# A change to a kernel

A Trainium2 kernel in raw Bass. Each change is traced through the code before it is run; then its result is given, and at the end why.

## The inputs

The reference program's inputs, by name, type and shape:

~~~text
L0_attn_x: float32 [1, 1024, 256]
L0_attn_Wq: float32 [16, 256, 16]
L0_attn_bq: float32 [16, 16]
L0_attn_Wk: float32 [16, 256, 16]
L0_attn_bk: float32 [16, 16]
L0_attn_Wv: float32 [16, 256, 16]
L0_attn_bv: float32 [16, 16]
L0_attn_Wo: float32 [256, 256]
L0_attn_bo: float32 [256]
L0_ffn_router_w: float32 [32, 256]
L0_ffn_router_b: float32 [32]
L0_ffn_gate_w: float32 [32, 192, 256]
L0_ffn_up_w: float32 [32, 192, 256]
L0_ffn_down_w: float32 [32, 256, 192]
L0_ffn_shared_gate_w: float32 [192, 256]
L0_ffn_shared_up_w: float32 [192, 256]
L0_ffn_shared_down_w: float32 [256, 192]
L1_attn_wq: float32 [256, 256]
L1_attn_wk: float32 [256, 256]
L1_attn_wv: float32 [256, 256]
L1_attn_wo: float32 [256, 256]
L1_ffn_w_norm: float32 [256]
L1_ffn_w_router: float32 [256, 32]
L1_ffn_w_gate: float32 [32, 256, 176]
L1_ffn_w_up: float32 [32, 256, 176]
L1_ffn_w_down: float32 [32, 176, 256]
L1_ffn_sw_gate: float32 [256, 704]
L1_ffn_sw_up: float32 [256, 704]
L1_ffn_sw_down: float32 [704, 256]
L1_ffn_w_shared_gate: float32 [256, 1]
~~~

## The kernel

This version passes the check below. Parts that the changes do not touch are left out, as marked.

~~~python
import numpy as np
import concourse.bass as bass
from concourse import mybir
from contextlib import ExitStack
F32 = mybir.dt.float32
BF16 = mybir.dt.bfloat16
I32 = mybir.dt.int32
U32 = mybir.dt.uint32
ALU = mybir.AluOpType
ACT = mybir.ActivationFunctionType
AX = mybir.AxisListType
P = 128
T = 1024
NT = T // P
D = 256
KD = D // P
H = 16
DH = D // H
HG = 4
NG = H // HG
CH = 512
NC = T // CH
TPC = CH // P
E = 32
K = 4
# ... lines 26 to 29 left out
SKIP = float(1 << 20)
CAP = 128
# ... lines 32 to 35 left out
KQ = NPROD * DH
NSH = 2
KX = KQ + NSH
# ... lines 39 to 41 left out
HALF = P // 2
FULL = 1
SFULL = tuple(w // P for w in SHARED)
UPC = 2 * FULL + 1
EW = KD * UPC * P + D
TILES = (64, 32)
# ... lines 48 to 53 stand in the diff
TOKEN_AT = D + 2 * K
W = TOKEN_AT + 1
def exp_steps():
    return [(c, b) for c in range(NC) for b in range(TPC * (c + 1))]
# ... lines 58 to 68 left out
MAX_UNITS = max_units()
NMAX = len(MAX_UNITS)
RB = 3
# ... lines 72 to 95 left out
UNIT_NO = {x: n for n, x in enumerate(UNITS)}
EMPTIED = [sum(y[0] != "rows" for y in UNITS[:n + 1]) for n in range(len(UNITS))]
ROWS_DONE = [sum(y[0] == "rows" for y in UNITS[:n + 1]) for n in range(len(UNITS))]
DIAGONAL = [b >= TPC * c for c, b in STEPS]
# ... lines 100 to 111 stand in the diff
    def step(self, ins):
        self.n += 1
        ins.then_inc(self.sem, 1)
    def wait(self, back=0):
        self.eng.wait_ge(self.sem, self.n - back)
    def link(self, ins):
        self.step(ins)
        self.wait()
def build(nc, a, out):
    ctx = ExitStack()
    with ctx:
        sems = {}
        def S(name):
            if name not in sems:
                sems[name] = ctx.enter_context(nc.semaphore(name))
            return sems[name]
# ... lines 128 to 135 left out
        def sb(name, shape, dt=F32):
            return ctx.enter_context(nc.sbuf_tensor(name, shape, dt))
# ... lines 138 to 140 left out
        xres = sb("xres", [P, NT, D])
        xn = sb("xn", [P, NT, W])
        xT = sb("xT", [P, KD, T])
# ... lines 144 to 147 left out
        before = sb("before", [P, P], BF16)
        ones = sb("ones", [P, P], BF16)
        stats = sb("stats", [P, NT, 6])
        mv = sb("mv", [P, NT, 2])
        rstd = sb("rstd", [P, NT])
# ... lines 153 to 164 left out
        V = sb("V", [P, NT, H, 32])
        w_sgu = sb("w_sgu", [P, KD, 2 * SHARED[1]])
        w_sdn = sb("w_sdn", [P, SFULL[1] + 1, D])
        w_rt = sb("w_rt", [P, KD, E + 1])
        b_rt = sb("b_rt", [P, E])
        w_nm = sb("w_nm", [P, D])
        QA = sb("QA", [P, H, T], BF16)
        KA = sb("KA", [P, H, T], BF16)
        X = sb("X", [P, 10240])
# ... lines 174 to 194 left out
        onehot = X[:, 8192:9216].rearrange("p (t k e) -> p t k e", t=NT, k=K)
        prod = X[:, 9216:10240].rearrange("p (t k e) -> p t k e", t=NT, k=K)
# ... lines 197 to 199 left out
        own_first = sb("own_first", [P, RING])
        pause = sb("pause", [P, RING])
        own = sb("own", [P, RING])
        mine = sb("mine", [P, RING, K])
        egate = sb("egate", [P, RING])
# ... lines 205 to 211 stand in the diff
        tix = sb("tix", [P, NT, 8], U32)
        tixf = sb("tixf", [P, NT, K])
        picked = sb("picked", [P, NT, E], BF16)
        gate = sb("gate", [P, NT, K])
# ... lines 216 to 226 stand in the diff
        texp = X[0:1, 0:TILES[0]]
        texp_i = sb("texp_i", [1, TILES[0]], I32)
        tmap = X[0:1, 1024:1024 + TILES[0] * E]
        ps = ctx.enter_context(nc.psum_tensor("ps", [P, 8, CH], F32))
        block = ctx.enter_context(nc.Block())
        @block.sync
        def _(sp):
# ... lines 234 to 242 left out
            def row_of(dst, name, sem):
                n = dst.shape[1]
                sp.dma_start(dst[:, :], a[name].rearrange("(o n) -> o n", o=1).broadcast_to([P, n])).then_inc(sem, 16)
# ... lines 246 to 266 left out
            for L in range(2):
# ... lines 268 to 326 left out
                    sp.wait_ge(S("tile_expert"), 1)
# ... lines 328 to 337 left out
                for n in range(NC):
                    for x, dst in enumerate((shout, sum_odd)):
                        sp.dma_start(dst[:, n * TPC:(n + 1) * TPC, :],
                                     acc[L][x][n * CH:(n + 1) * CH, :].rearrange("(t p) d -> p t d", p=P))\
                          .then_inc(S(f"sums_in{L}_{n}"), 16)
                if L == 0:
                    expert_constants(1)
            for n in range(NC):
                sp.wait_ge(S("final"), TPC * (n + 1))
                sp.dma_start(out.rearrange("(t p) d -> p t d", p=P)[:, n * TPC:(n + 1) * TPC, :],
                             xres[:, n * TPC:(n + 1) * TPC, :]).then_inc(S("out"), 16)
            sp.wait_ge(S("out"), 16 * NC)
        @block.gpsimd
        def _(pool):
            ch = Chain(pool, S("pool_own"))
            ch.step(pool.memset(empty[:, 0:TOKEN_AT], 0.0))
            ch.step(pool.iota(empty[:, TOKEN_AT:W].bitcast(I32), pattern=[[0, 1]], base=T, channel_multiplier=1))
            for i in range(NT):
                ch.step(pool.iota(xn[:, i, TOKEN_AT:W].bitcast(I32), pattern=[[0, 1]], base=i * P, channel_multiplier=1))
            ch.step(pool.iota(own_first[:, :], pattern=[[P, RING]], base=0, channel_multiplier=1,
                              allow_small_or_imprecise_dtypes=True))
            for t in (identf, identb, mask_q):
# ... lines 360 to 366 stand in the diff
                              allow_small_or_imprecise_dtypes=True))
            ch.step(pool.iota(lev[:, :], pattern=[[P, NT]], base=0, channel_multiplier=0,
                              allow_small_or_imprecise_dtypes=True))
            ch.wait()
            pool.memset(empty[:, 0:1], 0.0).then_inc(S("empty"), 1)
            for t in (identf, identb):
                ch.step(pool.affine_select(out=t[:, :], in_=t[:, :], compare_op=ALU.not_equal, fill=1.0,
                                           base=0, pattern=[[-1, P]], channel_multiplier=1))
            ch.step(pool.affine_select(out=mask_q[:, :], in_=mask_q[:, :], compare_op=ALU.is_ge, fill=-BIG,
# ... lines 376 to 383 stand in the diff
            for L in range(2):
                if L == 1:
                    pool.wait_ge(S("e_down"), TILES[0])
                    pool.wait_ge(S("e_seen"), TILES[0])
                pool.memset(KA[ONES_AT:KX, :, :], 1.0).then_inc(S(f"k_ones{L}"), 1)
                pool.wait_ge(S(f"k_ones{L}"), 1)
                for m in range(KD):
                    if L == 1:
                        if m == 0:
                            pool.wait_ge(S("rope"), 32)
                        for j in range(2):
                            n = 2 * m + j
                            pool.wait_ge(S(f"qk_sb{L}"), (n + 1) * NC)
# ... lines 397 to 408 left out
                for st in range(NG * NSTEP):
# ... lines 410 to 412 left out
                    off = b * P - c * CH
                    block_p = probs[:, st % PB, :, off:off + P]
                    pool.wait_ge(S(f"exp{L}"), 2 * st + 2)
# ... lines 416 to 423 stand in the diff
                            out=slot_rows[L], out_offset=bass.IndirectOffsetOnAxis(ap=slot_i[:, n:n + 1], axis=0),
                            in_=xn[:, i, :], in_offset=None, bounds_check=TILES[L] * P - 1, oob_is_err=False)\
                            .then_inc(S(f"scattered{L}"), 16)
                def add_rows(blk, r):
                    i = blk * RING + r
                    pool.wait_ge(S("e_sb"), E0[L] + i + 1)
                    pool.tensor_tensor(pause[:, r:r + 1], empty[:, 0:1], empty[:, 1:2], ALU.add).then_inc(S("e_seen"), 1)
                    pool.wait_ge(S(f"acc_start{L}"), 16 * 3)
                    pool.indirect_dma_start(
                        out=acc[L][r % 2], out_offset=bass.IndirectOffsetOnAxis(ap=token[:, r:r + 1], axis=0),
                        in_=erows[:, r % 2, :], in_offset=None,
                        compute_op=ALU.add).then_inc(S(f"added_{r % 2}"), 16)
                for r in range(RING):
                    add_rows(0, r)
                with pool.Fori(1, TILES[L] // RING) as blk:
                    for r in range(RING):
                        add_rows(blk, r)
# ... lines 441 to 446 stand in the diff
                    for k in range(KD):
# ... lines 448 to 464 stand in the diff
                                mm = pe.matmul(ps[:, 4 + u % 4, :], w_qkv[:, j, k, m * P:(m + 1) * P],
                                               xT[:, k, n * CH:(n + 1) * CH], start=(k == 0), stop=(k == KD - 1))
                            mm.then_inc(S(f"qk_ps{L}"), 1)
# ... lines 468 to 470 left out
                for i in range(NT):
                    pe.wait_ge(S(f"qk_sb{L}"), 5 + i // 2)
                    dst = ps[:, 4 + i // 2, i % 2 * D:(i % 2 + 1) * D]
                    for k in range(KD):
                        mm = pe.matmul(dst, xT[:, k, i * P:(i + 1) * P], w_qkv[:, 2, k, :],
                                       start=(k == 0), stop=(k == KD - 1 and L == 1))
                    if L == 0:
                        mm = pe.matmul(dst, ones_row[:, :], bias_v[0:1, :], start=False, stop=True)
                    mm.then_inc(S(f"v_ps{L}"), 1)
                def unit(x):
# ... lines 481 to 487 left out
                    if x[0] == "max":
                        _, g, u = x
                        _, i, h0, nh, s0, w = MAX_UNITS[u]
                        for j in range(nh):
                            h = HG * g + h0 + j
                            diag = s0 + w == (i + 1) * P
                            mm = pe.matmul(ps[:, bank, j * w:(j + 1) * w], QA[0:KQ, h, i * P:(i + 1) * P],
                                           KA[0:KQ, h, s0:s0 + w], start=True, stop=not diag)
                            if diag:
                                mm = pe.matmul(ps[:, bank, (j + 1) * w - P:(j + 1) * w], identb[:, :], mask_q[:, :],
# ... lines 498 to 511 left out
                def scores(st, p):
# ... lines 513 to 519 left out
                    for x in range(2):
                        h = HG * g + 2 * p + x
                        mm = pe.matmul(ps[:, 4 + 2 * p + x, off:CH], KA[0:KX, h, b * P:(b + 1) * P],
                                       QA[0:KX, h, c * CH + off:(c + 1) * CH], start=True, stop=True)
                    mm.then_inc(S(f"sc{L}"), 1)
                def weigh(st):
# ... lines 526 to 534 left out
                    for x in range(HG):
                        mm = pe.matmul(ps[32 * x:32 * x + 32, RB, off:CH], V[:, b, HG * g + x, :],
                                       probs[:, st % PB, x, off:CH], start=(b == 0), stop=(b == TPC * (c + 1) - 1))
                    mm.then_inc(S(f"pv{L}"), 1)
                for x in SCHEDULE:
                    if x[0] == "max" and x[2] == 0:
                        pe.wait_ge(S(f"qa_rows{L}_{x[1]}"), 16 * (len(Q_PARTS) + len(K_PARTS)))
# ... lines 542 to 552 left out
                transposes(f"y{L}", y, [units_out] * NC)
                pe.wait_ge(S(f"w_o{L}"), 16)
                pe.wait_ge(S(f"exp{L}"), 2 * NSTEP * NG)
# ... lines 556 to 562 stand in the diff
                                       start=(k == 0), stop=(k == KD - 1 and L == 1))
# ... lines 564 to 579 stand in the diff
                def shared_up(u):
                    n, j = divmod(u, nsc)
                    if u >= 2:
                        pe.wait_ge(S(f"s_act{L}"), u - 1)
                    for x in range(2 if j < SFULL[L] else 1):
                        col = (x * SFULL[L] + j if j < SFULL[L] else 2 * SFULL[L]) * P
                        for k in range(KD):
                            mm = pe.matmul(ps[:, 2 * (u % 2) + x, :], w_sgu[:, k, col:col + P],
# ... lines 588 to 603 stand in the diff
                for i in range(NT):
                    pe.wait_ge(S(f"s_act{L}"), nsc * (i // TPC + 1))
                    if i >= 2:
                        pe.wait_ge(S(f"sh_sb{L}"), i - 1)
                    for j in range(nsc):
                        rows_j = P if j < SFULL[L] else srest
                        mm = pe.matmul(ps[:, 6 + i % 2, 0:D], actv[0:rows_j, j, i * P:(i + 1) * P],
                                       w_sdn[0:rows_j, j, :], start=(j == 0), stop=(j == nsc - 1))
                    mm.then_inc(S(f"sh_down{L}"), 1)
                def e_transpose(blk, r, first):
# ... lines 614 to 617 left out
                    for k in range(KD):
                        mm = pe.transpose(ps[:, r % 2, k * P:(k + 1) * P], rows[:, r, k * P:(k + 1) * P], identf[:, :])
                    mm.then_inc(S("e_tr"), 1)
                def e_up(blk, r, first):
# ... lines 622 to 626 left out
                    for m in range(UPC):
                        for k in range(KD):
                            col = (k * UPC + m) * P
                            mm = pe.matmul(ps[:, 2 + r % 2, m * P:(m + 1) * P], w_ex[:, r, col:col + P],
                                           rowsT[:, r % 2, k, :], start=(k == 0), stop=(k == KD - 1))
                    mm.then_inc(S("e_up"), 1)
                def e_down(blk, r, first):
# ... lines 634 to 640 left out
                    mm = pe.matmul(ps[:, 4 + r % 2, 0:D], eact[0:erest, r % 2, P:2 * P], w_rest[0:erest, r, :],
                                   start=False, stop=True)
                    mm.then_inc(S("e_down"), 1)
                def e_block(blk, first, last):
                    for r in range(RING):
                        if not (last and r == RING - 1):
                            e_transpose(blk + (r + 1) // RING, (r + 1) % RING, first and r + 1 < RING)
# ... lines 648 to 654 stand in the diff
                e_transpose(0, 0, True)
                e_block(0, True, False)
                with pe.Fori(1, TILES[L] // RING - 1) as blk:
                    e_block(blk, False, False)
                e_block(TILES[L] // RING - 1, False, True)
                e_down(TILES[L] // RING - 1, RING - 1, False)
        @block.scalar
# ... lines 662 to 677 stand in the diff
                xT_copy(f"a{L}")
                if L == 0:
                    act.wait_ge(S("bias_qkv"), 32)
                if L == 1:
                    act.wait_ge(S("summed0"), NC)
                for m in range(KD):
                    for j in range(2):
                        for n in range(NC):
# ... lines 686 to 691 left out
                            else:
                                nc.scalar.activation(dst, ps[:, 4 + u % 4, :], ACT.Copy).then_inc(S(f"qk_sb{L}"), 1)
# ... lines 694 to 720 left out
                def pv_copy(n):
# ... lines 722 to 725 left out
                    nc.scalar.activation(pv_sb[:, n % 2, :], ps[:, RB, :], ACT.Copy).then_inc(S(f"pv_sb{L}"), 1)
                for x in SCHEDULE:
                    if x[0] == "score":
                        exps(*x[1:])
                    elif x[0] == "rows":
                        _, g, c = x
# ... lines 732 to 734 left out
                        nc.scalar.activation(mT[:, c * CH:(c + 1) * CH], ps[0:NSH * HG, UNIT_NO[x] % RB, :],
                                             ACT.Copy).then_inc(S(f"maxT{L}"), 1)
                    elif x[0] == "weigh":
                        g, s = divmod(x[1], NSTEP)
                        if s in (TPC - 1, NSTEP - 1):
                            pv_copy(NC * g + (s == NSTEP - 1))
                xT_copy(f"y{L}")
                act.wait_ge(S("scaled"), SCALED[f"output{L}"])
# ... lines 743 to 754 stand in the diff
                    nc.scalar.activation(sgate[:, :], lg[:, :, E], ACT.Tanh, scale=0.5).then_inc(S("sgate"), 1)
                for u in range(nsc * NC):
                    act.wait_ge(S(f"s_gu{L}"), u + 1)
                    if u >= 2:
                        act.wait_ge(S(f"s_act{L}"), u - 1)
                    if u % nsc < SFULL[L]:
                        ins = nc.scalar.activation(ssilu[:, u % 2, :], ps[:, 2 * (u % 2), :], ACT.Silu)
                    else:
                        ins = nc.scalar.activation(ssilu[HALF:HALF + srest, u % 2, :], ps[0:srest, 2 * (u % 2), :],
                                                   ACT.Silu)
                    ins.then_inc(S(f"s_silu{L}"), 1)
                if L == 0:
                    for i in range(NT):
                        act.wait_ge(S("sh_down0"), i + 1)
                        nc.scalar.activation(shout[:, i, :], ps[:, 6 + i % 2, 0:D], ACT.Copy).then_inc(S("sh_sb0"), 1)
# ... lines 770 to 798 left out
                    act.wait_ge(S("tile_expert"), 1)
# ... lines 800 to 810 left out
        def _(dve):
            ch = Chain(dve, S("dve_own"))
            v = nc.vector
            def inv_sqrt(dst, src, eps, t0, t1):
                y, half, sq = dst[:, t0:t1], rs_half[:, t0:t1], rs_sq[:, t0:t1]
# ... lines 816 to 822 left out
            def scales(t0, t1):
# ... lines 824 to 826 left out
                ch.wait()
# ... lines 828 to 830 left out
            def add_normed(stage, src, last=False):
                for i in range(NT):
                    dve.wait_ge(S("normed"), NORMED[stage] + i + 1)
                    ins = v.tensor_tensor(xres[:, i, :], xres[:, i, :], src[:, i, :], ALU.add)
                    if last:
                        ins.then_inc(S("final"), 1)
                        continue
                    ch.step(ins)
                    if i >= 1:
                        ch.wait(back=1 if i == 1 else 2)
                        ch.step(v.bn_stats(stats[:, i - 1, :], xres[:, i - 1, :]))
                if not last:
# ... lines 843 to 848 stand in the diff
                    dve.wait_ge(S(f"x_in{n}"), 16)
# ... lines 850 to 855 stand in the diff
                        q = qkf[:, j, m, :]
                        dve.wait_ge(S(f"qk_sb{L}"), (n + 1) * NC)
                        if n == 0:
# ... lines 859 to 863 left out
                        v.tensor_tensor(q, by_cos[:, j, :], swapped[:, j, :], ALU.add).then_inc(S("roped"), 1)
# ... lines 865 to 868 left out
                for x in UNITS:
# ... lines 870 to 873 left out
                    if x[0] == "max":
                        _, g, u = x
                        part, i, h0, nh, _, w = MAX_UNITS[u]
# ... lines 877 to 879 left out
                        if u == NMAX - 1:
# ... lines 881 to 884 left out
                            v.scalar_tensor_tensor(nb[:, :, 1, :], mx[:, 1, :, :], -1.0, nb[:, :, 0, :],
                                                   ALU.mult, ALU.subtract).then_inc(S(f"neg_max{L}"), 1)
                    else:
                        g, c = divmod(x[1], NC)
                        t = ps[:, n % RB, :].rearrange("p (i h d) -> p i h d", i=TPC, h=HG)
                        ch.link(v.reciprocal(rden[:, c, :, :], t[:, :, :, DH]))
                        v.tensor_tensor(
                            y[:, TPC * c:TPC * (c + 1), HG * DH * g:HG * DH * (g + 1)].rearrange(
                                "p i (h d) -> p i h d", h=HG),
# ... lines 894 to 904 stand in the diff
                    ch.link(v.tensor_tensor(msq[:, :], msq[:, :], mv[:, :, 1], ALU.mult))
                    inv_sqrt(msq, msq[:, :], RMS_EPS, 0, NT)
                    for i in range(NT):
# ... lines 908 to 999 stand in the diff
                        ins = v.tensor_tensor(actv[:, j, n * CH:(n + 1) * CH], ps[:, 2 * (u % 2) + 1, :],
                                              ssilu[:, u % 2, :], ALU.mult)
                    else:
                        up = slice(HALF, HALF + srest)
# ... lines 1004 to 1009 stand in the diff
                        v.scalar_tensor_tensor(shout[:, i, :], ps[:, 6 + i % 2, 0:D], sgate[:, i:i + 1], hb[:, i, :],
                                               ALU.mult, ALU.add).then_inc(S("sh_sb1"), 1)
                def e_pick(blk, r, first):
# ... lines 1013 to 1017 left out
                    v.scalar_tensor_tensor(mine[:, r, :], rows[:, r, SLOTS_AT:GATES_AT], own[:, r:r + 1],
                                           rows[:, r, GATES_AT:TOKEN_AT], ALU.is_equal, ALU.mult).then_inc(S("e_pick"), 1)
                    v.tensor_copy(token[:, r:r + 1], rows[:, r, TOKEN_AT:W].bitcast(I32)).then_inc(S("e_pick"), 1)
                def e_gate(blk, r):
                    i = blk * RING + r
                    dve.wait_ge(S("e_pick"), 2 * (E0[L] + i) + 2)
                    v.tensor_reduce(egate[:, r:r + 1], mine[:, r, :], AX.X, ALU.add).then_inc(S("e_gate"), 1)
# ... lines 1025 to 1050 left out
                        v.tensor_scalar(own[:, :], own[:, :], float(RING * P), None, ALU.add).then_inc(S("own"), 1)
# ... lines 1052 to 1087 left out
        fill = [(0, 0)] * (gate.ndim - 1) + [(0, HALF - (gate.shape[-1] - n))]
        both = np.concatenate([gate[..., :n], upw[..., :n], np.pad(gate[..., n:], fill), np.pad(upw[..., n:], fill)],
                              axis=-1)
# ... lines 1091 to 1118 left out
~~~

## The check

Each version is built for the chip and then run in the instruction-level simulator with its race detector on. The run must end, and the outputs must be finite and agree with the reference within bounds. A version can fail by a data race, a semaphore race, a deadlock, NaN or inf, wrong values, a read of memory that it has not written, or a refusal by the build. The simulator fills memory that was never written with NaN and refuses most reads of bytes that still belong to an earlier tile.

## Change 1, to the kernel above

~~~diff
--- before.py
+++ after.py
@@ -48,6 +48,7 @@
 E0 = (0, TILES[0])
 R0 = (0, TILES[0] // 4)
 NR = (E, E + 1)
+SLOT_TILES = ((0, 2), (2, NT))
 RING = 4
 SLOTS_AT = D
 GATES_AT = D + K
@@ -100,12 +101,15 @@
 def masked_steps(st):
     g, s = divmod(st, NSTEP)
     return g * sum(DIAGONAL) + sum(DIAGONAL[:s + 1])
-NORMS = (("attention0a", TPC), ("attention0b", TPC), ("output0", NT), ("experts0", NT), ("sum0", NT),
-         ("attention1", NT), ("output1", NT), ("experts1", NT), ("sum1", NT))
+NORMS = (("attention0a", TPC), ("attention0b", TPC), ("output0", NT), ("experts0", TPC), ("sum0", NT),
+         ("attention1", TPC), ("output1", NT), ("experts1", NT), ("sum1", NT))
 SCALED = {name: n + 1 for n, (name, _) in enumerate(NORMS)}
 NORMED = {name: sum(t for _, t in NORMS[:n]) for n, (name, _) in enumerate(NORMS)}
 DVE_PARTS = ((0, 0), (0, 1))
 POOL_PARTS = ((1, 0), (1, 1))
+TURNS = tuple(f"{x}{L}" for L in range(2) for x in ("a", "y", "f"))
+def turned(tag):
+    return KD * TURNS.index(tag)
 class Chain:
     def __init__(self, eng, sem):
         self.eng, self.sem, self.n = eng, sem, 0
@@ -205,7 +209,8 @@
         token = sb("token", [P, RING], I32)
         iota_e = sb("iota_e", [P, E])
         iota_t = sb("iota_t", [1, TILES[0]])
-        lt_e = sb("lt_e", [P, E, E], BF16)
+        upto = sb("upto", [E, 2, E], BF16)
+        upto_n = sb("upto_n", [E, 2 * E], BF16)
         lev = sb("lev", [P, NT])
         lg = sb("lg", [P, NT, E + 1])
         top = sb("top", [P, NT, 8])
@@ -216,11 +221,11 @@
         gall = sb("gall", [P, NT, E])
         gsum = sb("gsum", [P, NT])
         sgate = sb("sgate", [P, NT])
-        cnt = sb("cnt", [P, E])
-        ntile = sb("ntile", [P, E])
+        cnt = sb("cnt", [E, 1])
+        levels = sb("levels", [E, NT])
+        ntile = sb("ntile", [E, 1])
         tbeg = sb("tbeg", [P, E])
-        tend = sb("tend", [P, E])
-        big1 = X[:, 0:E * E]
+        tend = sb("tend", [1, E])
         dest = sb("dest", [P, NT, E])
         slot = sb("slot", [P, NT, K])
         slot_i = sb("slot_i", [P, NT * K], I32)
@@ -360,7 +365,7 @@
                 ch.step(pool.memset(t[:, :], 0.0))
             for t in (before, ones, ones_row):
                 ch.step(pool.memset(t[:, :], 1.0))
-            ch.step(pool.memset(lt_e[:, :, :], 1.0))
+            ch.step(pool.memset(upto[:, :, :], 1.0))
             ch.step(pool.iota(iota_e[:, :], pattern=[[1, E]], base=0, channel_multiplier=0,
                               allow_small_or_imprecise_dtypes=True))
             ch.step(pool.iota(iota_t[:, :], pattern=[[1, TILES[0]]], base=0, channel_multiplier=0,
@@ -376,8 +381,9 @@
                                        base=0, pattern=[[-1, P]], channel_multiplier=1))
             ch.step(pool.affine_select(out=before[:, :], in_=before[:, :], compare_op=ALU.is_ge, fill=0.0,
                                        base=-1, pattern=[[1, P]], channel_multiplier=-1))
-            ch.step(pool.affine_select(out=lt_e[:, :, :], in_=lt_e[:, :, :], compare_op=ALU.is_ge, fill=0.0,
-                                       base=-1, pattern=[[1, E], [-1, E]], channel_multiplier=0))
+            for x in range(2):
+                ch.step(pool.affine_select(out=upto[:, x, :], in_=upto[:, x, :], compare_op=ALU.is_ge, fill=0.0,
+                                           base=x - 1, pattern=[[1, E]], channel_multiplier=-1))
             ch.wait()
             pool.memset(empty[:, 0:1], 0.0).then_inc(S("consts"), 1)
             pool.wait_ge(S("consts"), 1)
@@ -416,8 +422,10 @@
                     pool.affine_select(out=block_p, in_=block_p, compare_op=ALU.is_ge, fill=0.0, base=0,
                                        pattern=[[0, HG], [1, P]], channel_multiplier=-1).then_inc(S(f"masked{L}"), 1)
                 pool.wait_ge(S(f"slots_empty{L}"), 16 * TILES[L] // 8)
-                pool.wait_ge(S(f"slot_no{L}"), 1)
                 for i in range(NT):
+                    for c, (t0, _) in enumerate(SLOT_TILES):
+                        if i == t0:
+                            pool.wait_ge(S(f"slot_no{L}"), 2 * (c + 1))
                     for k in range(K):
                         n = i * K + k
                         pool.indirect_dma_start(
@@ -441,6 +449,8 @@
         @block.tensor
         def _(pe):
             pe.wait_ge(S("consts"), 1)
+            def turn_out(tag, n):
+                return S("xT_act" if n == 0 else "xT_dve"), turned(tag) + KD
             def transposes(tag, src, ready):
                 for n in range(NC):
                     pe.wait_ge(*ready[n])
@@ -448,17 +458,18 @@
                         for i in range(TPC):
                             mm = pe.transpose(ps[:, KD * n + k, i * P:(i + 1) * P],
                                               src[:, TPC * n + i, k * P:(k + 1) * P], identf[:, :])
-                        mm.then_inc(S(f"xTp_{tag}"), 1)
+                        mm.then_inc(S("turned"), 1)
             for L in range(2):
                 first = NORMED["attention0a" if L == 0 else "attention1"]
-                transposes(f"a{L}", xn, [(S("normed"), first + TPC * (n + 1)) for n in range(NC)])
+                transposes(f"a{L}", xn, [(S("normed"), first + TPC),
+                                         (S("normed"), first + NT) if L == 0 else (S("normed_dve"), NT)])
                 pe.wait_ge(S(f"w_qkv{L}"), 16)
                 u = 0
                 for m in range(KD):
                     for j in range(2):
                         for n in range(NC):
                             if m == 0:
-                                pe.wait_ge(S(f"xT_a{L}"), KD * (n + 1))
+                                pe.wait_ge(*turn_out(f"a{L}", n))
                             if u >= 4:
                                 pe.wait_ge(S(f"qk_sb{L}"), u - 3)
                             for k in range(KD):
@@ -556,7 +567,8 @@
                 if L == 0:
                     pe.wait_ge(S("bias_o"), 48)
                 for i in range(NT):
-                    pe.wait_ge(S(f"xT_y{L}"), KD * (i // TPC + 1))
+                    if i % TPC == 0:
+                        pe.wait_ge(*turn_out(f"y{L}", i // TPC))
                     dst = ps[:, 4 + i // 2, i % 2 * D:(i % 2 + 1) * D]
                     for k in range(KD):
                         mm = pe.matmul(dst, xT[:, k, i * P:(i + 1) * P], w_o[:, k, :],
@@ -564,16 +576,18 @@
                     if L == 0:
                         mm = pe.matmul(dst, ones_row[:, :], bias_o[0:1, :], start=False, stop=True)
                     mm.then_inc(S(f"attn_proj{L}"), 1)
-                xn_done = (S("normed"), NORMED["experts0"]) if L == 0 else (S("xn_f1"), 0)
-                transposes(f"f{L}", xn, [(xn_done[0], xn_done[1] + TPC * (n + 1)) for n in range(NC)])
+                transposes(f"f{L}", xn, [(S("normed"), NORMED["experts0"] + TPC), (S("normed_dve"), TPC)] if L == 0
+                           else [(S("xn_f1"), TPC), (S("xn_f1"), NT)])
                 pe.wait_ge(S(f"w_router{L}"), 16)
                 for i in range(NT):
                     if i % TPC == 0:
-                        pe.wait_ge(S(f"xT_f{L}"), KD * (i // TPC + 1))
+                        pe.wait_ge(*turn_out(f"f{L}", i // TPC))
                     for k in range(KD):
-                        mm = pe.matmul(ps[:, 4, i * NR[L]:(i + 1) * NR[L]], xT[:, k, i * P:(i + 1) * P],
-                                       w_rt[:, k, 0:NR[L]], start=(k == 0), stop=(k == KD - 1))
-                mm.then_inc(S(f"logits_ps{L}"), 1)
+                        mm = pe.matmul(ps[:, 4 + i // TPC, i % TPC * NR[L]:(i % TPC + 1) * NR[L]],
+                                       xT[:, k, i * P:(i + 1) * P], w_rt[:, k, 0:NR[L]],
+                                       start=(k == 0), stop=(k == KD - 1))
+                    if i % TPC == TPC - 1:
+                        mm.then_inc(S(f"logits_ps{L}"), 1)
                 pe.wait_ge(S(f"w_shared{L}"), 48)
                 srest, erest = SHARED[L] - SFULL[L] * P, INTER[L] - P
                 nsc = SFULL[L] + 1
@@ -588,16 +602,25 @@
                                            xT[:, k, n * CH:(n + 1) * CH], start=(k == 0), stop=(k == KD - 1))
                     mm.then_inc(S(f"s_gu{L}"), 1)
                 shared_up(0)
-                shared_up(1)
-                pe.wait_ge(S(f"picked{L}"), 1)
+                if L == 1:
+                    shared_up(1)
+                pe.wait_ge(S(f"picked{L}"), NC)
+                if L == 0:
+                    for j in range(NT):
+                        mm = pe.matmul(ps[0:E, 5, 0:1], picked[:, j, :], ones[:, 0:1], start=(j == 0), stop=(j == NT - 1))
+                    mm.then_inc(S("counts"), 1)
                 for i in range(NT):
                     for j in range(i + 1):
-                        mm = pe.matmul(ps[:, 5, i * E:(i + 1) * E], (ones if j < i else before)[:, :],
+                        mm = pe.matmul(ps[:, 4, i * E:(i + 1) * E], (ones if j < i else before)[:, :],
                                        picked[:, j, :], start=(j == 0), stop=(j == i))
-                for j in range(NT):
-                    mm = pe.matmul(ps[:, 5, NT * E:(NT + 1) * E], ones[:, :], picked[:, j, :],
-                                   start=(j == 0), stop=(j == NT - 1))
                 mm.then_inc(S(f"ranks{L}"), 1)
+                if L == 0:
+                    pe.wait_ge(S("upto_n"), 1)
+                    pe.matmul(ps[:, 5, E:3 * E], ones[0:E, :], upto_n[:, :], start=True, stop=True)\
+                      .then_inc(S("begins"), 1)
+                    shared_up(1)
+                for u in range(2, nsc * NC):
+                    shared_up(u)
                 for u in range(2, nsc * NC):
                     shared_up(u)
                 actv = acts[:, 0:nsc * T].rearrange("p (c t) -> p c t", c=nsc)
@@ -648,7 +671,6 @@
                         e_up(blk, r, first)
                         if not (first and r == 0):
                             e_down(blk + (-1 if r == 0 else 0), (r - 1) % RING, first)
-                pe.wait_ge(S(f"logits_sb{L}"), 1)
                 pe.wait_ge(S(f"dest_done{L}"), 1)
                 pe.wait_ge(S(f"s_act{L}"), nsc * NC)
                 pe.wait_ge(S(f"sh_sb{L}"), NT)
@@ -662,16 +684,13 @@
         def _(act):
             for L in range(2):
                 def xT_copy(tag):
-                    for n in range(NC):
-                        for k in range(KD):
-                            u = KD * n + k
-                            act.wait_ge(S(f"xTp_{tag}"), u + 1)
-                            nc.scalar.activation(xT[:, k, n * CH:(n + 1) * CH], ps[:, u, :], ACT.Copy)\
-                              .then_inc(S(f"xT_{tag}"), 1)
+                    for k in range(KD):
+                        act.wait_ge(S("turned"), NC * turned(tag) + k + 1)
+                        nc.scalar.activation(xT[:, k, 0:CH], ps[:, k, :], ACT.Copy).then_inc(S("xT_act"), 1)
                 def norm(i, dst, src):
                     nc.scalar.activation(dst, src, ACT.Identity, bias=shift[:, i:i + 1], scale=rstd[:, i:i + 1])\
                       .then_inc(S("normed"), 1)
-                for n in range(NC):
+                for n in range(NC if L == 0 else 1):
                     act.wait_ge(S("scaled"), SCALED["attention0a"] + n if L == 0 else SCALED["attention1"])
                     for i in range(TPC * n, TPC * (n + 1)):
                         norm(i, xn[:, i, 0:D], xres[:, i, :])
@@ -743,12 +762,12 @@
                 for i in range(NT):
                     norm(i, hb[:, i, :], ps[:, 4 + i // 2, i % 2 * D:(i % 2 + 1) * D])
                 act.wait_ge(S("scaled"), SCALED[f"experts{L}"])
-                for i in range(NT):
+                for i in range(TPC if L == 0 else NT):
                     norm(i, xn[:, i, 0:D] if L == 0 else hb[:, i, :], xres[:, i, :])
                 xT_copy(f"f{L}")
                 srest, erest = SHARED[L] - SFULL[L] * P, INTER[L] - P
                 nsc = SFULL[L] + 1
-                act.wait_ge(S(f"less_top{L}"), 1)
+                act.wait_ge(S(f"less_top{L}"), 1 + L)
                 nc.scalar.activation(gate[:, :, :], gate[:, :, :], ACT.Exp).then_inc(S(f"gate_exp{L}"), 1)
                 if L == 1:
                     nc.scalar.activation(gall[:, :, :], gall[:, :, :], ACT.Exp).then_inc(S(f"gate_exp{L}"), 1)
@@ -843,6 +862,14 @@
                     ch.wait(back=1)
                     ch.step(v.bn_stats(stats[:, NT - 1, :], xres[:, NT - 1, :]))
                     scales(0, NT)
+            def norm_second_half():
+                for i in range(TPC, NT):
+                    v.tensor_scalar(xn[:, i, 0:D], xres[:, i, :], mv[:, i, 0:1], rstd[:, i:i + 1],
+                                    ALU.subtract, ALU.mult).then_inc(S("normed_dve"), 1)
+            def xT_copy(tag):
+                for k in range(KD):
+                    dve.wait_ge(S("turned"), NC * turned(tag) + KD + k + 1)
+                    v.tensor_copy(xT[:, k, CH:T], ps[:, KD + k, :]).then_inc(S("xT_dve"), 1)
             halves = (list(range(0, TPC)), list(range(TPC, NT)))
             for L in range(2):
                 for n in range(NC if L == 0 else 0):
@@ -850,6 +877,9 @@
                     for i in halves[n]:
                         ch.step(v.bn_stats(stats[:, i, :], xres[:, i, :]))
                     scales(TPC * n, TPC * (n + 1))
+                if L == 1:
+                    norm_second_half()
+                xT_copy(f"a{L}")
                 for m in range(KD):
                     for j in range(2 if L == 1 else 0):
                         n = 2 * m + j
@@ -894,11 +924,14 @@
                             t[:, :, :, 0:DH],
                             rden[:, c, :, :].rearrange("p i (h o) -> p i h o", o=1).broadcast_to([P, TPC, HG, DH]),
                             ALU.mult).then_inc(S(f"unit_out{L}"), 1)
+                xT_copy(f"y{L}")
                 for i in range(NT):
                     dve.wait_ge(S(f"attn_proj{L}"), i // 2 * 2 + 2)
                     ch.step(v.bn_stats(stats[:, i, :], ps[:, 4 + i // 2, i % 2 * D:(i % 2 + 1) * D]))
                 scales(0, NT)
                 add_normed(f"output{L}", hb)
+                if L == 0:
+                    norm_second_half()
                 if L == 1:
                     dve.wait_ge(S("scaled"), SCALED["experts1"])
                     ch.link(v.tensor_tensor(msq[:, :], rstd[:, :], rstd[:, :], ALU.mult))
@@ -908,92 +941,41 @@
                         dve.wait_ge(S("normed"), NORMED["experts1"] + i + 1)
                         v.scalar_tensor_tensor(xn[:, i, 0:D], hb[:, i, :], msq[:, i:i + 1], w_nm[:, :],
                                                ALU.mult, ALU.mult).then_inc(S("xn_f1"), 1)
+                xT_copy(f"f{L}")
                 if L == 0:
                     dve.wait_ge(S("bias_o"), 48)
-                dve.wait_ge(S(f"logits_ps{L}"), 1)
-                lps = ps[:, 4, 0:NT * NR[L]].rearrange("p (t e) -> p t e", t=NT)
-                if L == 0:
-                    ins = v.tensor_tensor(lg[:, :, 0:E], lps,
-                                          b_rt[:, :].rearrange("p (o e) -> p o e", o=1).broadcast_to([P, NT, E]), ALU.add)
-                else:
-                    ins = v.tensor_copy(lg[:, :, :], lps)
-                ins.then_inc(S(f"logits_sb{L}"), 1)
-                dve.wait_ge(S(f"logits_sb{L}"), 1)
-                for i in range(NT):
-                    ch.step(v.max(top[:, i, :], lg[:, i, 0:E]))
-                ch.wait()
-                for i in range(NT):
-                    ch.step(v.max_index(tix[:, i, :], top[:, i, :], lg[:, i, 0:E]))
-                ch.wait()
-                ch.link(v.tensor_copy(tixf[:, :, :], tix[:, :, 0:K]))
-                ch.link(v.tensor_tensor(
-                    onehot, iota_e[:, :].rearrange("p (a b e) -> p a b e", a=1, b=1).broadcast_to([P, NT, K, E]),
-                    tixf[:, :, :].rearrange("p t (k o) -> p t k o", o=1).broadcast_to([P, NT, K, E]), ALU.is_equal))
-                with nc.allow_low_precision(reason="zeros and ones"):
-                    v.tensor_reduce(picked[:, :, :], onehot.rearrange("p t k e -> p t e k"), AX.X, ALU.add)\
-                     .then_inc(S(f"picked{L}"), 1)
-                ins = v.tensor_tensor(gate[:, :, :], top[:, :, 0:K], top[:, :, 0:1].broadcast_to([P, NT, K]), ALU.subtract)
-                if L == 1:
-                    ch.step(ins)
-                    ins = v.tensor_tensor(gall[:, :, :], lg[:, :, 0:E], top[:, :, 0:1].broadcast_to([P, NT, E]),
-                                          ALU.subtract)
+                for n, tiles in enumerate(halves):
+                    t0, t1 = tiles[0], tiles[-1] + 1
+                    dve.wait_ge(S(f"logits_ps{L}"), n + 1)
+                    lps = ps[:, 4 + n, 0:TPC * NR[L]].rearrange("p (t e) -> p t e", t=TPC)
+                    if L == 0:
+                        ch.link(v.tensor_tensor(
+                            lg[:, t0:t1, 0:E], lps,
+                            b_rt[:, :].rearrange("p (o e) -> p o e", o=1).broadcast_to([P, TPC, E]), ALU.add))
+                    else:
+                        ch.link(v.tensor_copy(lg[:, t0:t1, :], lps))
+                    for i in tiles:
+                        ch.step(v.max(top[:, i, :], lg[:, i, 0:E]))
                     ch.wait()
-                ins.then_inc(S(f"less_top{L}"), 1)
-                dve.wait_ge(S(f"ranks{L}"), 1)
-                rank = ps[:, 5, 0:NT * E].rearrange("p (t e) -> p t e", t=NT)
-                if L == 0:
-                    ch.link(v.tensor_copy(cnt[:, :], ps[:, 5, NT * E:(NT + 1) * E]))
-                    levels = big1[:, 0:E * NT].rearrange("p (e t) -> p e t", e=E)
-                    ch.link(v.tensor_tensor(levels, cnt[:, :].rearrange("p (e o) -> p e o", o=1).broadcast_to([P, E, NT]),
-                                            lev[:, :].rearrange("p (o t) -> p o t", o=1).broadcast_to([P, E, NT]),
-                                            ALU.is_gt))
-                    ch.link(v.tensor_reduce(ntile[:, :], levels, AX.X, ALU.add))
-                    sq = big1.rearrange("p (e f) -> p e f", e=E)
-                    ch.link(v.tensor_tensor(sq, lt_e[:, :, :],
-                                            ntile[:, :].rearrange("p (o f) -> p o f", o=1).broadcast_to([P, E, E]),
-                                            ALU.mult))
-                    ch.link(v.tensor_reduce(tbeg[:, :], sq, AX.X, ALU.add))
-                    ch.step(v.tensor_tensor(tend[:, :], tbeg[:, :], ntile[:, :], ALU.add))
-                    ch.link(v.tensor_scalar(tbeg[:, :], tbeg[:, :], float(P), None, ALU.mult))
-                    v.tensor_tensor(dest[:, :, :], rank,
-                                    tbeg[:, :].rearrange("p (o e) -> p o e", o=1).broadcast_to([P, NT, E]), ALU.add)\
-                     .then_inc(S(f"dest_done{L}"), 1)
-                else:
-                    ch.step(v.tensor_scalar(dest[:, :, :], rank, CAP - 0.5, SKIP, ALU.is_gt, ALU.mult))
-                    ch.link(v.tensor_scalar(tbeg[:, :], iota_e[:, :], float(CAP), None, ALU.mult))
-                    ch.link(v.tensor_tensor(dest[:, :, :], dest[:, :, :], rank, ALU.add))
-                    v.tensor_tensor(dest[:, :, :], dest[:, :, :],
-                                    tbeg[:, :].rearrange("p (o e) -> p o e", o=1).broadcast_to([P, NT, E]), ALU.add)\
-                     .then_inc(S(f"dest_done{L}"), 1)
-                dve.wait_ge(S(f"dest_done{L}"), 1)
-                ch.link(v.tensor_tensor(prod, onehot, dest[:, :, :].rearrange("p t (o e) -> p t o e", o=1)
-                                        .broadcast_to([P, NT, K, E]), ALU.mult))
-                ch.link(v.tensor_reduce(slot[:, :, :], prod, AX.X, ALU.add))
-                ch.step(v.tensor_copy(slot_i[:, :], slot[:, :, :].rearrange("p t k -> p (t k)")))
-                ch.step(v.tensor_copy(xn[:, :, SLOTS_AT:GATES_AT], slot[:, :, :]))
-                ch.step(v.tensor_copy(own[:, :], own_first[:, :]))
-                dve.wait_ge(S(f"gate_exp{L}"), 1 + L)
-                ch.link(v.tensor_reduce(gsum[:, :], gate[:, :, :] if L == 0 else gall[:, :, :], AX.X, ALU.add))
-                ch.link(v.reciprocal(gsum[:, :], gsum[:, :]))
-                if L == 0:
-                    ch.link(v.tensor_scalar(gsum[:, :], gsum[:, :], 1.8, None, ALU.mult))
-                v.tensor_tensor(xn[:, :, GATES_AT:TOKEN_AT], gate[:, :, :],
-                                gsum[:, :].rearrange("p (t o) -> p t o", o=1).broadcast_to([P, NT, K]), ALU.mult)\
-                 .then_inc(S(f"slot_no{L}"), 1)
-                if L == 1:
-                    dve.wait_ge(S("sgate"), 1)
-                    ch.link(v.tensor_scalar(sgate[:, :], sgate[:, :], 1.0, 0.5, ALU.add, ALU.mult))
-                if L == 0:
-                    m3 = tmap.rearrange("p (i e) -> p i e", i=TILES[0])
+                    for i in tiles:
+                        ch.step(v.max_index(tix[:, i, :], top[:, i, :], lg[:, i, 0:E]))
+                    if n == NC - 1:
+                        v.tensor_tensor(gate[:, :, :], top[:, :, 0:K], top[:, :, 0:1].broadcast_to([P, NT, K]),
+                                        ALU.subtract).then_inc(S(f"less_top{L}"), 1)
+                    ch.wait()
+                    ch.link(v.tensor_copy(tixf[:, t0:t1, :], tix[:, t0:t1, 0:K]))
                     ch.link(v.tensor_tensor(
-                        m3, iota_t[:, :].rearrange("p (i o) -> p i o", o=1).broadcast_to([1, TILES[0], E]),
-                        tend[0:1, :].rearrange("p (o e) -> p o e", o=1).broadcast_to([1, TILES[0], E]), ALU.is_ge))
-                    ch.link(v.tensor_reduce(texp, m3, AX.X, ALU.add))
-                    v.tensor_scalar(texp_i[:, :], texp, float(E - 1), None, ALU.min).then_inc(S("tile_expert"), 1)
+                        onehot[:, t0:t1],
+                        iota_e[:, :].rearrange("p (a b e) -> p a b e", a=1, b=1).broadcast_to([P, TPC, K, E]),
+                        tixf[:, t0:t1, :].rearrange("p t (k o) -> p t k o", o=1).broadcast_to([P, TPC, K, E]),
+                        ALU.is_equal))
+                    with nc.allow_low_precision(reason="zeros and ones"):
+                        v.tensor_reduce(picked[:, t0:t1, :], onehot[:, t0:t1].rearrange("p t k e -> p t e k"), AX.X,
+                                        ALU.add).then_inc(S(f"picked{L}"), 1)
                 srest, erest = SHARED[L] - SFULL[L] * P, INTER[L] - P
                 nsc = SFULL[L] + 1
                 actv = acts[:, 0:nsc * T].rearrange("p (c t) -> p c t", c=nsc)
-                for u in range(nsc * NC):
+                def shared_mult(u):
                     n, j = divmod(u, nsc)
                     dve.wait_ge(S(f"s_silu{L}"), u + 1)
                     if j < SFULL[L]:
@@ -1004,6 +986,64 @@
                         ins = v.tensor_tensor(actv[0:srest, j, n * CH:(n + 1) * CH], ps[up, 2 * (u % 2), :],
                                               ssilu[up, u % 2, :], ALU.mult)
                     ins.then_inc(S(f"s_act{L}"), 1)
+                if L == 0:
+                    dve.wait_ge(S("counts"), 1)
+                    ch.link(v.tensor_copy(cnt[:, :], ps[0:E, 5, 0:1]))
+                    ch.link(v.tensor_scalar(levels[:, :], lev[0:E, :], cnt[:, 0:1], None, ALU.is_lt))
+                    ch.link(v.tensor_reduce(ntile[:, :], levels[:, :], AX.X, ALU.add))
+                    v.tensor_scalar(upto_n[:, :], upto[:, :, :].rearrange("p a e -> p (a e)"), ntile[:, 0:1], None,
+                                    ALU.mult).then_inc(S("upto_n"), 1)
+                else:
+                    v.tensor_tensor(gall[:, :, :], lg[:, :, 0:E], top[:, :, 0:1].broadcast_to([P, NT, E]),
+                                    ALU.subtract).then_inc(S("less_top1"), 1)
+                dve.wait_ge(S(f"gate_exp{L}"), 1 + L)
+                ch.link(v.tensor_reduce(gsum[:, :], gate[:, :, :] if L == 0 else gall[:, :, :], AX.X, ALU.add))
+                ch.link(v.reciprocal(gsum[:, :], gsum[:, :]))
+                if L == 0:
+                    ch.link(v.tensor_scalar(gsum[:, :], gsum[:, :], 1.8, None, ALU.mult))
+                ch.link(v.tensor_tensor(xn[:, :, GATES_AT:TOKEN_AT], gate[:, :, :],
+                                        gsum[:, :].rearrange("p (t o) -> p t o", o=1).broadcast_to([P, NT, K]), ALU.mult))
+                if L == 1:
+                    dve.wait_ge(S("sgate"), 1)
+                    ch.link(v.tensor_scalar(sgate[:, :], sgate[:, :], 1.0, 0.5, ALU.add, ALU.mult))
+                    shared_mult(0)
+                    shared_mult(1)
+                dve.wait_ge(S(f"ranks{L}"), 1)
+                rank = ps[:, 4, 0:NT * E].rearrange("p (t e) -> p t e", t=NT)
+                if L == 0:
+                    dve.wait_ge(S("begins"), 1)
+                    ch.link(v.tensor_scalar(tbeg[:, :], ps[:, 5, E:2 * E], float(P), None, ALU.mult))
+                    ch.step(v.tensor_copy(tend[:, :], ps[0:1, 5, 2 * E:3 * E]))
+                    ins = v.tensor_tensor(dest[:, :, :], rank,
+                                          tbeg[:, :].rearrange("p (o e) -> p o e", o=1).broadcast_to([P, NT, E]), ALU.add)
+                    ch.wait()
+                else:
+                    ch.step(v.tensor_scalar(dest[:, :, :], rank, CAP - 0.5, SKIP, ALU.is_gt, ALU.mult))
+                    ch.link(v.tensor_scalar(tbeg[:, :], iota_e[:, :], float(CAP), None, ALU.mult))
+                    ch.link(v.tensor_tensor(dest[:, :, :], dest[:, :, :], rank, ALU.add))
+                    ins = v.tensor_tensor(dest[:, :, :], dest[:, :, :],
+                                          tbeg[:, :].rearrange("p (o e) -> p o e", o=1).broadcast_to([P, NT, E]), ALU.add)
+                ins.then_inc(S(f"dest_done{L}"), 1)
+                dve.wait_ge(S(f"dest_done{L}"), 1)
+                for t0, t1 in SLOT_TILES:
+                    n = t1 - t0
+                    ch.link(v.tensor_tensor(prod[:, t0:t1], onehot[:, t0:t1],
+                                            dest[:, t0:t1, :].rearrange("p t (o e) -> p t o e", o=1)
+                                            .broadcast_to([P, n, K, E]), ALU.mult))
+                    ch.link(v.tensor_reduce(slot[:, t0:t1, :], prod[:, t0:t1], AX.X, ALU.add))
+                    v.tensor_copy(slot_i[:, t0 * K:t1 * K], slot[:, t0:t1, :].rearrange("p t k -> p (t k)"))\
+                     .then_inc(S(f"slot_no{L}"), 1)
+                    v.tensor_copy(xn[:, t0:t1, SLOTS_AT:GATES_AT], slot[:, t0:t1, :]).then_inc(S(f"slot_no{L}"), 1)
+                ch.step(v.tensor_copy(own[:, :], own_first[:, :]))
+                if L == 0:
+                    m3 = tmap.rearrange("p (i e) -> p i e", i=TILES[0])
+                    ch.link(v.tensor_tensor(
+                        m3, iota_t[:, :].rearrange("p (i o) -> p i o", o=1).broadcast_to([1, TILES[0], E]),
+                        tend[:, :].rearrange("p (o e) -> p o e", o=1).broadcast_to([1, TILES[0], E]), ALU.is_ge))
+                    ch.link(v.tensor_reduce(texp, m3, AX.X, ALU.add))
+                    v.tensor_scalar(texp_i[:, :], texp, float(E - 1), None, ALU.min).then_inc(S("tile_expert"), 1)
+                for u in range(2 if L == 1 else 0, nsc * NC):
+                    shared_mult(u)
                 if L == 1:
                     for i in range(NT):
                         dve.wait_ge(S("sh_down1"), i + 1)
~~~

### Trace

1. The diff in order.
   - Constants: `SLOT_TILES`; `NORMS` gives `experts0` and `attention1` TPC; `turned(tag)`.
   - Buffers: `lt_e` becomes `upto`/`upto_n`; `cnt`, `levels`, `ntile` move to E partitions; `tend` becomes [1,E]; `big1` goes.
   - Pool: builds `upto` with two selects; the scatter waits on `slot_no` at 2 and 4.
   - PE: `turned`, `turn_out` and `normed_dve` waits; logits in banks 4 and 5; counts in bank 5; ranks in bank 4; begins in bank 5; `shared_up` calls reordered; a `logits_sb` wait removed.
   - ACT: copies only n=0 of xT; fewer norms; `less_top` waits for 1+L.
   - DVE: `norm_second_half`, `xT_copy`, routing by halves, `shared_mult` as a function, slots by `SLOT_TILES`.

2. Norm counts. ACT issues 4+4 for `attention0`, 8 for `output0`, 4 for `experts0`, 8 for `sum0`, 4 for `attention1`. These match `NORMS`, so `NORMED` agrees. DVE adds `normed_dve` 4 in layer 0 and 4 more in layer 1; PE waits for TPC=4 in f0 and NT=8 in a1. The counts close.

3. The `turned` counts. Each tag gives NC*KD=4 increments. Tag y0 has index 1, so `turned`=2: ACT waits for 4+1 and 4+2, DVE for 4+3 and 4+4. `xT_act` and `xT_dve` gain KD=2 per tag, and PE waits for 2+2=4. Both sides agree, and each semaphore has one incrementing engine.

4. Is xT overwritten while old matmuls read it? The copy waits for transposes that PE issues after those matmuls, and the Trainium skill's tensor-engine page states that MATMULs start and complete in program order. Closed.

5. `upto`: the select keeps e - p + x - 1 >= 0, so x=0 holds p < e and x=1 holds p <= e. `ones[0:E,:]` times `upto_n` yields starts at columns E:2E and ends at 2E:3E, on all 128 partitions. `levels` is lev < cnt, summed over NT entries: the ceiling of cnt/P. `cnt[:,0:1]` is linked before it serves as scalar. The values are right.

6. Banks 4 and 5. Logits halves are read by DVE with `ch.link` before `picked` reaches n+1; PE waits for NC=2 before writing counts into bank 5 and ranks into bank 4. The bank 5 begins matmul waits for `upto_n`, issued after the `cnt` copy is linked. No overlap there.

7. Could the layer-0 order deadlock? PE: `shared_up(0)`, `picked`>=2, counts, ranks, `upto_n`, begins, `shared_up(1)`. DVE: picked twice, counts, `upto_n`, `gate_exp0`, ranks, begins, slots, then `shared_mult`. ACT waits `less_top0`>=1, which the second half gives. In layer 1 `less_top1` reaches 2 after `gall`, and `shared_mult(0)` and `(1)` need only `s_gu` 1 and 2, issued before PE waits for `picked`. No cycle.

8. Scatter: `slot_no` rises by two per group; pool waits for 2 before i=0 and 4 before i=2. Gates are linked before that. One engine increments, so the thresholds have one meaning.

9. The `shared_up` hunk. After `shared_up(1)` the diff adds `for u in range(2, nsc * NC):` / `shared_up(u)`, and the following unchanged lines are the same two lines. Does the added pair replace the old one? The hunk header is 16 lines to 25: ten context, six removed, fifteen added, which makes 16 and 25 with the pair both added and kept. The new file runs the loop twice, at every L.

10. Run it by hand with nsc=2 (one full chunk plus the rest, nsc*NC=4; the values of `SHARED` are left out). First pass: u=2 waits `s_act`>=1, writes banks 0 and 1, `s_gu`=3. u=3 waits `s_act`>=2, writes bank 2, `s_gu`=4. Second pass: u=2 again waits `s_act`>=1, already met, and writes banks 0 and 1 with `start=(k == 0)`; `s_gu`=5. u=3 waits >=2, also met; `s_gu`=6.

11. Who reads banks 0 and 1 at that time? ACT for u=2 waits `s_gu`>=3, met by the first pass, and reads `ps[:, 2 * (u % 2), :]`, bank 0, for Silu. DVE then reads bank 1 in `shared_mult(2)` and only afterwards raises `s_act` to 3. Does anything hold the second u=2 until `s_act` is 3? Its only printed wait is u-1=1, and the strongest wait before it on PE is 2, from u=3. Neither covers use 2. So the rewrite is unordered with ACT's read of bank 0 and DVE's read of bank 1. The second u=3 rewrite of bank 2 is likewise unordered with its ACT read.

12. Does rewriting the same values excuse it? No: the first matmul with `start` overwrites the full sum with a partial one. The Trainium skill's PSUM page also says a TensorE write and a ScalarE or VectorE read on one bank and quadrant at once is a collision, which the hardware neither arbitrates nor stalls.

13. With nsc=3 (u to 5), the second u=2 follows the first u=5, which waited for `s_act`>=4, so use 2 is finished; but bank 0 now holds use 4, and ACT waits for `s_gu`>=5 to read it. `s_act`>=4 covers uses 0..3 only, so the second u=2 may put chunk 2 data under use 4's read. That also loses right values, but the unordered access comes first.

14. Does the extra `s_gu` make a semaphore race or a hang? All its increments are on PE in order; ACT's wait of u+1 is met by the first pass's u. The surplus blocks nobody in the printed lines.

15. Weighing: the routing and norm rewiring closes at each count. The duplicated loop leaves PSUM banks 0 to 3 rewritten with no wait for their readers, in the first layer that has u>=2, visible to a race detector whatever the timing. Wrong values may follow, but the forecast is a data race on PSUM between PE and ACT or DVE.

Verdict before the run: it fails with a data race (chance of passing: 4 in 100).

### Result

The version failed with a data race.

~~~text
PsumBankConflict: PSUM bank conflict (core 0): Activation READ(ps) and the earlier PE WRITE(ps) both use PSUM bank 0, partitions 0-31, and nothing orders them: the earlier instruction is PE instruction #955 and engine Activation is only synchronized with PE instructions through #951.
Prior Instruction I-2409 :  PE Matmult out=[dt.float32@ps_set:[[4096, 128], [1, 512]]] in=[dt.float32@xT_set+1536:[[2048, 128], [1, 512]], dt.float32@w_sgu_set+1408:[[2816, 128], [1, 128]]] start_tensor_calc=False stop_tensor_calc=True tile_size=(128, 128) tile_position=(0, 0) 
Current Instruction I-4855 : ACT Activation wait:S[s_act0]>=1 out=[dt.float32@X_set+3072:[[10240, 128], [1, 512]]] in=[dt.float32@ps_set:[[4096, 128], [1, 512]], 0, 1, 0] func=ActivationFunctionType.Silu  update:S[s_silu0]++1
~~~

## Trying a fix

Steps 9 to 11 found it. PE #955 writes bank 0 from `xT_set+1536` and `w_sgu_set+1408`: k=1, n=1, column 0, the repeated u=2. ACT's Silu, waiting for `s_act0` at 1, is synchronized only through #951. The repair tried here issues each unit once.

~~~diff
--- before.py
+++ after.py
@@ -622,6 +622,4 @@
                 for u in range(2, nsc * NC):
                     shared_up(u)
-                for u in range(2, nsc * NC):
-                    shared_up(u)
                 actv = acts[:, 0:nsc * T].rearrange("p (c t) -> p c t", c=nsc)
                 for i in range(NT):
~~~

With one loop, each `s_gu` value names one unit, and `s_act` at u-1 covers the earlier readers of its bank pair. Both layers are mended, and units 0 and 1 are still issued before the loop. The patch adds no buffer or count. The main risk is a hidden fault in what the run had not reached: the slot groups, or layer 1's second-half norms and own-slot copy. The printed waits there appear to close, so passing is likely. Chance of passing: 88 in 100.

The patched version passed the check.

The patched version passed, which confirms that the repeated pass was the fault the check stopped at; it was not run on a chip. The patch cures it and adds no order. It gives up no part of the change, since only the surplus second pass of `shared_up` goes, and the printed lines show no second place to mend. The pass tests the change as a whole, so no other hunk is proven by a run of its own. The try counts the slot groups among what the run had not reached; on DVE in layer 0 that is false, since the Silu in the message waits for `s_act0` at 1, which DVE raises only after both slot groups.

## Why change 1 failed

The wait for `s_act` at `u - 1` guards a bank pair against the use two back, and so it holds for one ascending pass only. A repeated use meets it at once while that same use may still be read. The rule comes from the code's wait counts. Before the change one loop issued each use once, and that protected these lines. The Trainium skill's PSUM page makes such a write and read at once an error, so a chip is exposed too.

The trace in hindsight. The forecast was right: step 9 found the doubled loop, and steps 10 and 11 decided the case.

Step 7 says that `shared_mult(0)` and `(1)` "need only `s_gu` 1 and 2"; the code waits for `s_silu`, which in layer 1 ACT raises only after `less_top1` reaches 2 as well. DVE gives `less_top1` earlier, so the finding of no cycle stands.

One phrase of step 15 is false: "PSUM banks 0 to 3 rewritten", placed in the first layer with u>=2. The bank, the offsets and the four instructions from #951 to #955 in the message give nsc=2 in layer 0, whose second pass rewrites banks 0, 1 and 2 only, since u=3 has one x.

Step 2's count of 8 for `sum0` rests on left-out lines. Step 13's nsc=3 was a supposition; the 2816-element row of `w_sgu` gives `SHARED[1]` = 704 and nsc=6 in layer 1. The wrong values that steps 12 and 13 expect were not seen in a run, and the patched version cannot produce them that way, having one loop.

To carry over. When a diff adds a loop beside unchanged context lines, check whether the same loop already follows, and test whether each buffer's reuse wait still covers the last reader when the use is issued twice.
